# A change to a kernel

A Trainium2 kernel in raw Bass. Each change is traced through the code before it is run; then its result is given, and at the end why.

## The inputs

From the reference program:

~~~python
kernel_name = 'mk_prb_d1_jaxref_r4_48e697'
_drawn_inputs = setup_inputs
def setup_inputs(seed: int=0):
    np.random.seed(seed)
    _w = jnp.asarray
    def _L0_attn_setup():
        import jax, jax.numpy as jnp
        import numpy as np
        B, N, D = (4, 1024, 256)
        H, F = (16, 128)
        HD = D // H
        key = jax.random.key(seed)
        k1, k2, k3, k4, k5 = jax.random.split(key, 5)
        x = jax.random.normal(k1, (B, N, D), dtype=jnp.float32)
        W_qkv = jax.random.normal(k2, (3 * D, D), dtype=jnp.float32) * np.sqrt(2.0 / D)
        proj = jax.random.normal(k3, (H, HD, F), dtype=jnp.float32) / np.sqrt(HD)
        W_out = jax.random.normal(k4, (D, D), dtype=jnp.float32) * np.sqrt(2.0 / D)
        b_out = jnp.zeros((D,), dtype=jnp.float32)
        return {'x': x, 'W_qkv': W_qkv, 'proj': proj, 'W_out': W_out, 'b_out': b_out}
    _L0_attn_in = _L0_attn_setup()
    def _L0_ffn_setup():
        import jax, jax.numpy as jnp
        import numpy as np
        from jax import lax
        D = 256
        H = 1024
        E = 8
        TOPK = 2
        key = jax.random.key(seed)
        ks = jax.random.split(key, 7)
        s = 0.02
        return {'x': jax.random.normal(ks[0], (2, 512, D), dtype=jnp.float32), 'W1': jax.random.normal(ks[1], (E, D, H), dtype=jnp.float32) * s, 'b1': jnp.zeros((E, H), dtype=jnp.float32), 'W2': jax.random.normal(ks[2], (E, H, D), dtype=jnp.float32) * s, 'b2': jnp.zeros((E, D), dtype=jnp.float32), 'Wr': jax.random.normal(ks[3], (D, E), dtype=jnp.float32) * s, 'br': jnp.zeros((E,), dtype=jnp.float32)}
    _L0_ffn_in = _L0_ffn_setup()
    _d = {'L0_attn_x': _L0_attn_in['x'], 'L0_attn_W_qkv': _L0_attn_in['W_qkv'], 'L0_attn_proj': _L0_attn_in['proj'], 'L0_attn_W_out': _L0_attn_in['W_out'], 'L0_attn_b_out': _L0_attn_in['b_out'], 'L0_ffn_W1': _L0_ffn_in['W1'], 'L0_ffn_b1': _L0_ffn_in['b1'], 'L0_ffn_W2': _L0_ffn_in['W2'], 'L0_ffn_b2': _L0_ffn_in['b2'], 'L0_ffn_Wr': _L0_ffn_in['Wr'], 'L0_ffn_br': _L0_ffn_in['br']}
    _x0 = _d['L0_attn_x']
    _d['L0_attn_x'] = jax.random.normal(jax.random.fold_in(jax.random.key(seed), 1), (8, 512, 256), dtype=_x0.dtype)
    del _x0
    return _d
def setup_inputs(seed=0):
    import zlib
    import numpy as np
    out = dict(_drawn_inputs(seed))
    spreads = {'L0_attn_b_out': (0.0, 0.1),
     'L0_ffn_b1': (0.0, 0.319),
     'L0_ffn_b2': (0.0, 0.1),
     'L0_ffn_br': (0.0, 0.1)}
    factors = {'L0_attn_proj': 3.951}
    for name, (base, spread) in spreads.items():
        noise = np.random.default_rng([zlib.crc32(name.encode()), seed]).standard_normal(out[name].shape)
        drawn = base * np.exp(spread * noise) if base else spread * noise
        out[name] = jnp.asarray(drawn.astype(out[name].dtype))
    for name, factor in factors.items():
        out[name] = (out[name] * factor).astype(out[name].dtype)
    return out
~~~

## The kernel

This version passes the check below. Parts that the changes do not touch are left out, as marked.

~~~python
import concourse.bass as bass
from concourse import mybir
F32 = mybir.dt.float32
F32R = mybir.dt.float32r
BF16 = mybir.dt.bfloat16
I32 = mybir.dt.int32
U32 = mybir.dt.uint32
ACT = mybir.ActivationFunctionType
ALU = mybir.AluOpType
AX_X = mybir.AxisListType.X
P = 128
NB, NTOK, D = 8, 512, 256
TOKENS = NB * NTOK
HEADS, HD, FEAT = 16, 16, 128
KT = D // P
NT = NTOK // P
E, HID = 8, 1024
MT = HID // P
T = 256
SUB = T // P
CAP = TOKENS + T
ROWW = 272
W_COL, TOK_COL = D, D + E
SKIP = E * CAP
EPS = 1e-5
QKVR = 3 * D + E
PAIRS = HEADS // 2
SROWS = 97
C_ID, C_TRI, C_SLOT, C_TOK, C_PAD, C_SEL = 0, 128, 256, 288, 320, 324
C_END = C_SEL + 256
def constants():
# ... lines 32 to 36 left out
    c[:, C_SLOT:C_SLOT + NT * E] = np.tile(np.arange(E) * CAP - SKIP, NT)
# ... lines 38 to 43 left out
def build(nc, x, W_qkv, proj, W_out, b_out, W1, b1, W2, b2, Wr, br, consts, out):
    xg = nc.dram_tensor("xg", (E * CAP, ROWW), F32, kind="Internal").ap()
# ... lines 46 to 48 left out
    def sb_at(name, shape, dt, offset):
        return nc.alloc_sbuf_tensor_at(name, shape, dt, offset=offset)
    def sb(name, shape, dt):
        n = 2 if dt == BF16 else 4
        for s in shape[1:]:
            n *= s
        at = place[0]
        place[0] += (n + 63) // 64 * 64
        assert place[0] <= nc.sbuf_usable_end, (name, place[0])
        return sb_at(name, shape, dt, at)
# ... lines 59 to 65 left out
    counts = sb("counts", [1, 8, 16], F32)
    counts_i = sb("counts_i", [1, 4, 16], I32)
# ... lines 68 to 135 left out
    KB = 1024
# ... lines 137 to 155 left out
    def bank(name):
        return nc.alloc_psum_tensor(name, [P, 512], F32)
    F = [bank(f"F{i}") for i in range(4)]
    WK = [bank(f"WK{i}") for i in range(2)]
    NUM, DEN = bank("NUM"), bank("DEN")
    QK_BANK = [WK[0], WK[1], NUM, WK[0]]
    V_BANK = [WK[0], WK[1], NUM, WK[0]]
    SPREAD_BANK = [WK[1], NUM]
    PROJ_BANK = [NUM, WK[0]]
    STATE, POS = WK[1], WK[1]
    W_BANK = [[F[0], F[1]], [F[2], NUM]]
    KV = DEN
# ... lines 168 to 173 left out
    s_fill = sem("s_fill")
# ... lines 175 to 226 left out
    step = sem("step")
# ... lines 228 to 240 left out
    y_full = sem("y_full")
# ... lines 242 to 247 left out
    PIECES, PIECE = 4, 1024
    WO_DMAS = 4
    PRAW_DMAS = 6
    STACK_INC = 16 * 12
    SENT_INC = 16 * NT * 2
    MORE_INC = 16 * NT * (E - 2)
    def wait(eng, s, n):
        if not isinstance(n, int) or n > 0:
            eng.wait_ge(s, n)
    def stack(sp, dst, src, parts, done):
        for r in range(4):
            for part in parts:
                sp.dma_start(dst[32 * part:32 * part + 32, r:PAIRS:4, :].bitcast(F32),
                              src[32 * r:32 * r + 32, :, :].bitcast(F32)).then_inc(done, 16)
# ... lines 262 to 264 left out
    def _(sp):
# ... lines 266 to 283 left out
        def load_x(b):
            wait(sp, xn_rdy, b)
            sp.dma_start(xin[:, :, :], x_rows[b]).then_inc(x_ld, 16)
        def load_xres(b):
            sp.wait_ge(o_rdy, 2 * b + 2)
            sp.dma_start(xres[:, :, :], x_rows[b]).then_inc(xres_ld, 16)
        def stack_k(b):
            sp.wait_ge(qkh_rdy, 4 * b + 2)
            wait(sp, f_full, 32 * b - 16)
            stack(sp, Sk, kdh, (0, 2), sk_ld)
            sp.wait_ge(qkl_rdy, 4 * b + 2)
            stack(sp, Sk, kdl, (1,), sk_ld)
        def stack_q(b):
            sp.wait_ge(qkh_rdy, 4 * b + 4)
            wait(sp, f_full, 32 * b)
            stack(sp, Sq, qdh, (0, 2), sq_ld)
            sp.wait_ge(qkl_rdy, 4 * b + 4)
            stack(sp, Sq, qdl, (1,), sq_ld)
        def store_o(b):
            sp.wait_ge(o_rdy, 2 * b + 4)
            sp.dma_start(out_rows[b], o_sb[:, :, :]).then_inc(row_st, 16)
        load_x(1)
        sp.dma_start(b2bc[:, :], b2.rearrange("e d -> (e d)").partition_broadcast(P)).then_inc(b2_ld, 16)
        sp.wait_ge(s_fill, 1)
        stack_k(0)
        stack_q(0)
# ... lines 310 to 323 left out
        def load_raw(e):
            sp.dma_start(wraw[:, 0:2048], W1[e].rearrange("(k p) h -> p k h", p=P)).then_inc(raw_ld, 16)
            sp.dma_start(wraw[:, 2048:4096], W2[e].rearrange("(m p) d -> p m d", p=P)).then_inc(raw_ld, 16)
# ... lines 327 to 335 left out
        def load_rows(g, first):
            sp.wait_ge(grow_free, g + 1)
            sp.dma_start(grow[:, :, :],
                         xg[bass.ds(first, T), :].rearrange("(s p) c -> p s c", p=P)).then_inc(grow_ld, 16)
        def row_of(e, t):
            return nc.s_assert_within(t * T + e * CAP, 0, E * CAP - T,
                                      skip_runtime_bounds_check_because="a list has at most TOKENS rows")
        def tiles_of(e):
            first = sp.value_load(counts_i[0:1, 1, bass.ds(e, 1)], min_val=0, max_val=E * TOKENS // T)
            end = sp.value_load(counts_i[0:1, 1, bass.ds(e + 1, 1)], min_val=1, max_val=E * TOKENS // T)
            return first, end
        def first_rows(e):
            first, _ = tiles_of(e)
            load_rows(first, e * CAP)
        def other_rows(e):
            first, end = tiles_of(e)
            with sp.If(first + 1 < end):
                with sp.Fori(first + 1, end) as g:
                    load_rows(g, row_of(e, g - first))
# ... lines 355 to 373 left out
    def _(pe):
        def mm3(dst, wh_, wl_, mh_, ml_, first, last):
            nc.tensor.matmul(dst, wh_, mh_, start=first, stop=False)
            nc.tensor.matmul(dst, wh_, ml_, start=False, stop=False)
            return nc.tensor.matmul(dst, wl_, mh_, start=False, stop=last)
        def weights_T():
            pe.wait_ge(s_cst, 16)
            pe.wait_ge(s_w, 32)
            for k in range(KT):
                for c in range(6):
                    last = nc.tensor.transpose(W_BANK[k][c // 4][:, c % 4 * P:(c % 4 + 1) * P],
                                               wnat[:, c, k * P:(k + 1) * P], ident)
                last.then_inc(s_wT, 1)
        def weights_out_T():
            pe.wait_ge(s_b, 32)
            nc.tensor.transpose(DEN[:, 0:E * MT], b1nat[:, :], cst[0:E * MT, C_ID:C_ID + E * MT])
            pe.wait_ge(s_wo, 16 * WO_DMAS)
            for k in range(KT):
                for c in range(2):
                    last = nc.tensor.transpose(F[3][:, k * D + c * P:k * D + (c + 1) * P],
                                               wnat[:, 6 + c, k * P:(k + 1) * P], ident)
            last.then_inc(s_woT, 1)
        def tokens_T(b, k):
            pe.wait_ge(xn_rdy, b + 1)
            for n in range(NT):
                last = nc.tensor.transpose(WK[k][:, n * P:(n + 1) * P], xn[:, n, k * P:(k + 1) * P], ident)
            last.then_inc(xT_full, 1)
        def qk_group(b, i):
            pe.wait_ge(xtl_rdy, 2 * b + 2)
            col = (D, D + P, 0, P)[i]
            for k in range(KT):
                last = mm3(QK_BANK[i][:, :], WTh[:, k, col:col + P], WTl[:, k, col:col + P],
                           xTh[:, k, :], xTl[:, k, :], k == 0, k == KT - 1)
            last.then_inc(qk_full, 1)
        def v_logits(b, n):
            if n == 0:
                pe.wait_ge(qkl_rdy, 4 * b + 4)
            if n == 3:
                pe.wait_ge(v_rdy, NT * b + 1)
            tok = slice(n * P, (n + 1) * P)
            for k in range(KT):
                last = mm3(V_BANK[n][:, 0:D + E], xTh[:, k, tok], xTl[:, k, tok],
                           WTh[:, k, 2 * D:QKVR], WTl[:, k, 2 * D:QKVR], k == 0, k == KT - 1)
            last.then_inc(v_full, 1)
        def prefix(b):
            pe.wait_ge(mask_rdy, b + 1)
            nc.tensor.matmul(POS[:, 0:NT * E], tri[:, :], mskb[:, :, :], start=True, stop=False)
            nc.tensor.matmul(POS[:, 0:NT * E], ones[:, :], cumb[:, :, :], start=False, stop=True)
            nc.tensor.matmul(POS[:, NT * E:NT * E + NT], ones[:, :], tie[:, :],
                             start=True, stop=True).then_inc(pos_full, 1)
        def unit(b, u):
            wait(pe, feat, 32 * b + u - 3)
# ... lines 426 to 440 left out
        def kv(b, n):
            pe.wait_ge(feat, 32 * b + 4 * n + 4)
            if n == 0:
                pe.wait_ge(v_rdy, NT * b + NT)
                wait(pe, den_read, b)
            for c in range(4):
                for j in range(4):
                    h = 4 * c + j
                    last = nc.tensor.matmul(KV[32 * j:32 * j + 32, c * P:(c + 1) * P], vext[:, n, h, :],
                                            kp[:, n % 2, h * FEAT:(h + 1) * FEAT],
                                            start=n == 0 and c == 0, stop=n == NT - 1, skip_group_check=True)
            last.then_inc(kv_done, 1)
        def state_T(b):
            pe.wait_ge(kv_rdy, b + 1)
            for c in range(4):
                last = nc.tensor.transpose(STATE[:, c * P:(c + 1) * P], kv_sb[:, c * P:(c + 1) * P], ident)
            last.then_inc(state_full, 1)
        def attn_wait(b, g, s):
            if s == 0:
                pe.wait_ge(state_rdy, b + 1)
            pe.wait_ge(feat, 32 * b + 20 + 8 * g + 4 * s)
        def attn_den(b, g, s):
            attn_wait(b, g, s)
            for j in range(4):
                h = 8 * g + 4 * s + j
                last = nc.tensor.matmul(DEN[32 * j:32 * j + 32, :], den_w[:, h, :], qp[:, h, :],
                                        start=g == 0 and s == 0, stop=g == 1 and s == 1,
                                        skip_group_check=True)
            if g == 1 and s == 1:
                last.then_inc(den_done, 1)
        def attn_num(b, g, s):
            attn_wait(b, g, s)
            if s == 0:
                wait(pe, num_rdy, 2 * b + g)
            for j in range(4):
                h = 8 * g + 4 * s + j
                last = nc.tensor.matmul(NUM[32 * j:32 * j + 32, :], num_w[:, h, :], qp[:, h, :],
                                        start=s == 0, stop=s == 1)
            if s == 1:
                last.then_inc(attn_done, 1)
        def spread(b, g):
            pe.wait_ge(rec_rdy, b + 1)
            nc.tensor.matmul(SPREAD_BANK[g][:, :], cst[:, C_SEL + P * g:C_SEL + P * (g + 1)], rec_sb[:, :],
                             start=True, stop=True).then_inc(spread_full, 1)
        def project(b, i):
            pe.wait_ge(atl_rdy, 2 * b + 2)
            for n in range(2):
                tok = slice((2 * i + n) * P, (2 * i + n + 1) * P)
                for g in range(2):
                    last = mm3(PROJ_BANK[i][:, n * D:(n + 1) * D], ath[:, g, tok], atl[:, g, tok],
                               WOh[:, g, :], WOl[:, g, :], g == 0, g == 1)
            last.then_inc(proj_full, 1)
        def rows_T(g):
            pe.wait_ge(grow_ld, 16 * g + 16)
            pe.wait_ge(grow_free, g + 1)
            for k in range(KT):
                for s in range(SUB):
                    last = nc.tensor.transpose(WK[0][:, k * T + s * P:k * T + (s + 1) * P],
                                               grow[:, s, k * P:(k + 1) * P], ident)
            last.then_inc(gx_full, 1)
        def iteration(b, first=False, last=False):
            for u in range(32):
                unit(b, u)
# ... lines 504 to 517 left out
                if u == 9:
                    pe.wait_ge(pos_read, b + 1)
                    if not last:
                        tokens_T(b + 1, 1)
                    else:
                        pe.wait_ge(tot_rdy, 1)
                        nc.tensor.matmul(POS[:, 0:E], ones[:, :], totb[:, :],
                                         start=True, stop=True).then_inc(pos_full, 1)
                if u == 11:
                    kv(b, 1)
# ... lines 528 to 539 left out
                if u == 17 and not first:
                    if not last:
                        pe.wait_ge(qkl_rdy, 4 * b + 6)
                    else:
                        pe.wait_ge(pos_read, b + 2)
                    spread(b - 1, 0)
                if u == 18 and not first:
                    if not last:
                        pe.wait_ge(qkl_rdy, 4 * b + 7)
                    else:
                        pe.wait_ge(num_rdy, 2 * b)
                    spread(b - 1, 1)
# ... lines 552 to 565 left out
                if u == 23:
                    if not last:
                        pe.wait_ge(v_rdy, NT * b + 6)
                    else:
                        pe.wait_ge(at_rdy, 2 * b - 1)
                    state_T(b)
                if u == 24 and not first:
                    if not last:
                        pe.wait_ge(v_rdy, NT * b + 7)
                    else:
                        pe.wait_ge(at_rdy, 2 * b)
                    project(b - 1, 0)
                if u == 25 and not first:
                    if not last:
                        pe.wait_ge(v_rdy, NT * b + 8)
                    else:
                        pe.wait_ge(o_rdy, 2 * b)
                    project(b - 1, 1)
                if u == 27:
                    if first:
                        pe.wait_ge(v_rdy, NT * b + 7)
                    else:
                        pe.wait_ge(o_rdy, 2 * b + 1)
                    attn_num(b, 0, 0)
                if u == 26:
                    attn_den(b, 0, 0)
                if u == 28:
                    attn_den(b, 0, 1)
                if u == 29:
                    attn_num(b, 0, 1)
                if u == 30:
                    if not last:
                        pe.wait_ge(state_rdy, b + 1)
                        prefix(b + 1)
                    else:
                        pe.wait_ge(o_rdy, 2 * b + 2)
                        rows_T(0)
        weights_T()
        for k in range(KT):
            tokens_T(0, k)
        weights_out_T()
        pe.wait_ge(s_setup, 1)
        for i in range(4):
            if i == 3:
                pe.wait_ge(qkl_rdy, 1)
            qk_group(0, i)
        for n in range(NT):
            v_logits(0, n)
        pe.wait_ge(v_rdy, 2)
        prefix(0)
        pe.wait_ge(s_stack, 1)
        iteration(0, first=True)
        with pe.Fori(1, NB - 1) as b:
            iteration(b)
        iteration(NB - 1, last=True)
        def ffn1(g, w, m):
            w1 = [t[w][:, 0:2048].rearrange("p (k h) -> p k h", k=KT) for t in (wh, wl)]
            hid = slice(m * P, (m + 1) * P)
            pe.wait_ge(gelu, MT * g + m + 1)
            for k in range(KT):
                last = mm3(F[m % 4][:, 0:T], w1[0][:, k, hid], w1[1][:, k, hid],
                           gxh[:, k, :], gxl[:, k, :], k == 0, k == KT - 1)
            last.then_inc(h_full, 1)
        def ffn2(g, w, s):
            w2 = [t[w][:, 2048:4096].rearrange("p (m d) -> p m d", m=MT) for t in (wh, wl)]
            pe.wait_ge(y_read, SUB * g + s + 1)
            row = slice(s * P, (s + 1) * P)
            for m in range(MT):
                if s == 0 and m % 2 == 0:
                    pe.wait_ge(hl_rdy, 4 + 4 * g + m // 2 + 1)
                last = mm3((NUM, DEN)[s][:, 0:D], hh[:, m, row], hl[:, m, row],
                           w2[0][:, m, :], w2[1][:, m, :], m == 0, m == MT - 1)
            last.then_inc(y_full, 1)
        def tile(g, e, w):
            pe.wait_ge(w_rdy, e + 1)
            pe.wait_ge(grow_free, g + 2)
            for m in range(MT):
                ffn1(g, w, m)
            rows_T(g + 1)
            for s in range(SUB):
                ffn2(g, w, s)
        attn_den(NB - 1, 1, 0)
        pe.sem_inc(y_full, SUB)
        pe.wait_ge(w_rdy, 1)
        pe.wait_ge(grow_free, 2)
        for m in range(MT):
            if m < 4:
                pe.wait_ge(feat, 32 * NB - 3 + m)
            ffn1(0, 0, m)
            if m == 1:
                attn_den(NB - 1, 1, 1)
                attn_num(NB - 1, 1, 0)
                attn_num(NB - 1, 1, 1)
            if m == 4:
                pe.wait_ge(state_rdy, NB)
                spread(NB - 1, 0)
                pe.wait_ge(num_rdy, 2 * NB)
                spread(NB - 1, 1)
            if m == 6:
                pe.wait_ge(at_rdy, 2 * NB)
                project(NB - 1, 0)
                project(NB - 1, 1)
        pe.wait_ge(o_rdy, 2 * NB + 2)
        rows_T(1)
        for s in range(SUB):
            ffn2(0, 0, s)
        def tiles_of(e):
            first = pe.value_load(counts_i[0:1, 1, bass.ds(e, 1)], min_val=0, max_val=E * TOKENS // T)
            end = pe.value_load(counts_i[0:1, 1, bass.ds(e + 1, 1)], min_val=1, max_val=E * TOKENS // T)
            return first, end
        def expert(e, w):
            first, end = tiles_of(e)
            with pe.Fori(first, end) as g:
                tile(g, e, w)
        _, end = tiles_of(0)
        with pe.If(end > 1):
            with pe.Fori(1, end) as g:
                tile(g, 0, 0)
        with pe.Fori(0, E // 2 - 1) as i:
            expert(2 * i + 1, 1)
            expert(2 * i + 2, 0)
        expert(E - 1, 1)
    @block.scalar
    def _(act):
        A = nc.scalar.activation
        def weights_qkv_hi():
            A(WTh[:, :, 3 * D:QKVR], wr_nat[:, :, :], ACT.Copy)
            for k in range(KT):
                act.wait_ge(s_wT, k + 1)
                for c in (0, 4):
                    last = A(WTh[:, k, c * P:min(c + 4, 6) * P], W_BANK[k][c // 4][:, 0:min(4, 6 - c) * P], ACT.Copy)
            last.then_inc(s_wTh, 1)
        def projections_hi():
            act.wait_ge(s_praw, 16 * PRAW_DMAS)
            A(phi[64:96, :, :], praw[64:96, :, :], ACT.Copy).then_inc(s_wTh, 1)
        def weights_out_hi():
            act.wait_ge(s_woT, 1)
            A(WOh[:, :, :], F[3][:, :].rearrange("p (k d) -> p k d", k=KT), ACT.Copy).then_inc(s_wTh, 1)
        def tokens_hi(b, k):
            act.wait_ge(xT_full, 2 * b + k + 1)
            A(xTh[:, k, :], WK[k][:, :], ACT.Copy).then_inc(xth_rdy, 1)
        def qk_hi(b, i):
            act.wait_ge(qk_full, 4 * b + i + 1)
            if i % 2 == 0:
                wait(act, (sk_ld, sq_ld)[i // 2], STACK_INC * b)
            A((kdh, qdh)[i // 2][:, i % 2, :], QK_BANK[i][:, :], ACT.Copy).then_inc(qkh_rdy, 1)
        def v_copy(b, n):
            act.wait_ge(v_full, NT * b + n + 1)
            if n == 0:
                wait(act, dlt_rdy, b)
                wait(act, kv_done, NT * b)
            A(lraw[:, n, :], V_BANK[n][:, D:D + E], ACT.Copy).then_inc(lraw_rdy, 1)
            A(vext[:, n, :, 0:HD], V_BANK[n][:, 0:D].rearrange("p (h d) -> p h d", d=HD),
              ACT.Copy).then_inc(v_rdy, 1)
        def route(b):
            act.wait_ge(dlt_rdy, b + 1)
            A(ex[:, :, :], dlt[:, :, :], ACT.Exp).then_inc(ex_rdy, 1)
        def relu(b, u):
            f = 32 * b + u
            act.wait_ge(f_full, f + 1)
            wait(act, feat, f - 3)
            A(e_ring[:, u % 4, :], F[u % 4][:, :], ACT.Relu, bias=1.0, scale=-1.0).then_inc(relu_done, 1)
        def exp(b, u):
            act.wait_ge(relu_done, 32 * b + u + 1)
            A(e_ring[:, u % 4, :], e_ring[:, u % 4, :], ACT.Exp, scale=-1.0).then_inc(exp_done, 1)
        def at_hi(b, g):
            act.wait_ge(at_rdy, 2 * b + g + 1)
            A(ath[:, g, :], at[:, g, :], ACT.Copy).then_inc(ath_rdy, 1)
        def copy_num(b, g):
            act.wait_ge(attn_done, 2 * b + g + 1)
            wait(act, at_rdy, 2 * (b - 1) + g + 1)
            A(num_sb[:, g, :], NUM[:, :], ACT.Copy).then_inc(num_rdy, 1)
        def state(b):
            act.wait_ge(state_full, b + 1)
            wait(act, attn_done, 2 * b)
            st = STATE[:, :].rearrange("p (h c) -> p h c", c=32)
            for s in range(2):
                A(num_w[:, :, :].rearrange("p (g s j) c -> p g s j c", s=2, j=4)[:, :, s, :, 16 * s:16 * s + HD],
                  st.rearrange("p (g s j) c -> p g s j c", s=2, j=4)[:, :, s, :, 0:HD], ACT.Copy)
            for c in range(4):
                last = A(den_w[:, 4 * c:4 * c + 4, c:c + 1], st[:, 4 * c:4 * c + 4, HD:HD + 1], ACT.Copy)
            last.then_inc(state_rdy, 1)
        def rows_hi(g):
            act.wait_ge(gx_full, g + 1)
            A(gxh[:, :, :], WK[0][:, :].rearrange("p (k t) -> p k t", k=KT), ACT.Copy).then_inc(gxh_rdy, 1)
        def iteration(b, first=False, last=False):
            relu(b, 0)
            for u in range(32):
                if u < 31:
                    relu(b, u + 1)
                exp(b, u)
                if u == 5 and not first:
                    copy_num(b - 1, 1)
                if u in (6, 8) and not last:
                    tokens_hi(b + 1, (u - 6) // 2)
                if 11 <= u < 15 and not last:
                    qk_hi(b + 1, u - 11)
                if u in (17, 18) and not first:
                    at_hi(b - 1, u - 17)
                if 18 <= u < 22 and not last:
                    v_copy(b + 1, u - 18)
                if u == 22:
                    state(b)
                if last and 20 <= u < 24:
                    weights_hi(0, 0, u - 20)
                if u == 27 and not last:
                    route(b + 1)
                if u == 30 and last:
                    rows_hi(0)
                if u == 30:
                    copy_num(b, 0)
        def weights_hi(e, w, c):
            if c == 0:
                act.wait_ge(raw_ld, 32 * e + 32)
                if isinstance(e, int) and e == 0:
                    act.wait_ge(kv_done, NT * NB)
            cols = slice(c * PIECE, (c + 1) * PIECE)
            A(wh[w][:, cols], wraw[:, cols], ACT.Copy).then_inc(wh_rdy, 1)
        act.wait_ge(s_fill, 1)
        act.wait_ge(s_w, 32)
        weights_qkv_hi()
        for k in range(KT):
            tokens_hi(0, k)
        projections_hi()
        qk_hi(0, 0)
        qk_hi(0, 1)
        qk_hi(0, 2)
        qk_hi(0, 3)
        weights_out_hi()
        for n in range(NT):
            v_copy(0, n)
        route(0)
        iteration(0, first=True)
        with act.Fori(1, NB - 1) as b:
            iteration(b)
        iteration(NB - 1, last=True)
        def hidden(g, w, q):
            act.wait_ge(hl_rdy, 4 * g + q + 1)
            for m in (2 * q, 2 * q + 1):
                act.wait_ge(h_full, MT * g + m + 1)
                A(h32[:, m, :], F[m % 4][:, 0:T], ACT.Gelu, bias=b1c[:, w, m:m + 1]).then_inc(gelu, 1)
            if q == 0:
                act.wait_ge(y_full, SUB * g + SUB)
            act.wait_ge(gelu, 4 + MT * g + 2 * q + 2)
            A(hh[:, 2 * q:2 * q + 2, :], h32[:, 2 * q:2 * q + 2, :], ACT.Copy).then_inc(hh_rdy, 1)
        def tile(g, e, w, next_weights=False):
            act.wait_ge(w_rdy, e + 1)
            for q in range(MT // 2):
                hidden(g, w, q)
            rows_hi(g + 1)
            if next_weights:
                for c in range(PIECES):
                    weights_hi(e + 1, 1 - w, c)
        act.sem_inc(gelu, 4)
        act.wait_ge(w_rdy, 1)
        hidden(0, 0, 0)
        copy_num(NB - 1, 1)
        hidden(0, 0, 1)
        for g in range(2):
            at_hi(NB - 1, g)
        hidden(0, 0, 2)
        hidden(0, 0, 3)
        rows_hi(1)
        act.wait_ge(o_rdy, 2 * NB + 2)
        act.dma_start(out_rows[NB - 1], o_sb[:, :, :]).then_inc(row_st, 16)
        for c in range(PIECES):
            weights_hi(1, 1, c)
        def first_tile(e, w, next_weights=True):
            first = act.value_load(counts_i[0:1, 1, bass.ds(e, 1)], min_val=0, max_val=E * TOKENS // T)
            tile(first, e, w, next_weights)
        def other_tiles(e, w):
            first = act.value_load(counts_i[0:1, 1, bass.ds(e, 1)], min_val=0, max_val=E * TOKENS // T)
            end = act.value_load(counts_i[0:1, 1, bass.ds(e + 1, 1)], min_val=1, max_val=E * TOKENS // T)
            with act.If(first + 1 < end):
                with act.Fori(first + 1, end) as g:
                    tile(g, e, w)
        with act.Fori(0, E // 2 - 1) as i:
            other_tiles(2 * i, 0)
            first_tile(2 * i + 1, 1)
            other_tiles(2 * i + 1, 1)
            first_tile(2 * i + 2, 0)
        other_tiles(E - 2, 0)
        first_tile(E - 1, 1, next_weights=False)
        other_tiles(E - 1, 1)
    @block.vector
    def _(dve):
        V = nc.vector
        chain = [0, 0]
        def link(ins):
            ins.then_inc(step, 1)
            chain[1] += 1
        def join():
            dve.wait_ge(step, chain[0] + chain[1])
        def f32(t):
            return t.bitcast(F32)
        V.memset(cum[:, :, :], 0.0)
        link(V.memset(zrows[:, :, :], 0.0))
        V.memset(ones[:, :], 1.0)
        V.memset(counts[:, :, :], 0.0)
        join()
        def weights_qkv_lo():
            dve.wait_ge(s_cst, 16)
            V.tensor_copy(tri[:, :], cst[:, C_TRI:C_TRI + P])
            V.tensor_copy(zrows[:, :, TOK_COL], cst[:, C_PAD:C_PAD + SUB])
            dve.wait_ge(s_wTh, 1)
            for k in range(KT):
# ... lines 872 to 877 left out
        def stack_projections():
            dve.wait_ge(s_praw, 16 * PRAW_DMAS)
            V.tensor_copy(stacked_proj[0:64, :, :], praw[0:64, :, :])
            dve.wait_ge(s_wTh, 2)
            V.tensor_tensor(stacked_proj[64:96, :, :], praw[64:96, :, :], f32(phi[64:96, :, :]), ALU.subtract)
            dve.wait_ge(s_fill, 1)
            V.tensor_copy(stacked_proj[96:97, :, :], praw[96:97, :, :])
        def weights_out_lo():
            dve.wait_ge(s_wTh, 3)
            V.tensor_tensor(WOl[:, :, :], F[3][:, :].rearrange("p (k d) -> p k d", k=KT), f32(WOh[:, :, :]), ALU.subtract)
            V.tensor_copy(b1T[:, :], DEN[:, 0:E * MT]).then_inc(s_stack, 1)
        def norm_stats(b, lo, hi):
            dve.wait_ge(x_ld, 16 * b + 16)
            for n in range(lo, hi):
                last = V.bn_stats(stats[:, n, :], xin[:, n, :])
            link(last)
        def norm_var(b):
            for n in range(NT):
                last = V.bn_aggr(mv[:, n, :], stats[:, n, :])
            link(last)
        def norm_guess(b):
            join()
            link(V.tensor_scalar(var[:, :], mv[:, :, 1], EPS, None, ALU.add))
            join()
            link(V.tensor_scalar(rbits[:, :], var[:, :].bitcast(I32), 1, None, ALU.logical_shift_right))
            join()
            link(V.tensor_scalar(rs[:, 0, :].bitcast(I32), rbits[:, :], -1.0, float(0x5F3759DF), ALU.mult, ALU.add))
        def norm_newton(b, i):
            y, z = rs[:, i % 2, :], rs[:, 1 - i % 2, :]
            join()
            link(V.tensor_tensor(rtmp[:, 0, :], y, y, ALU.mult))
            join()
            link(V.scalar_tensor_tensor(rtmp[:, 1, :], rtmp[:, 0, :], -0.5, var[:, :], ALU.mult, ALU.mult))
            join()
            link(V.scalar_tensor_tensor(z, rtmp[:, 1, :], 1.5, y, ALU.add, ALU.mult))
        def norm_rows(b, lo, hi):
            if lo == 0:
                join()
                wait(dve, rows_rdy, b)
            for n in range(lo, hi):
                last = V.tensor_scalar(xn[:, n, :], xin[:, n, :], mv[:, n, 0:1], rs[:, 1, n:n + 1],
                                       ALU.subtract, ALU.mult)
            if hi == NT:
                last.then_inc(xn_rdy, 1)
        def tokens_lo(b, k):
            dve.wait_ge(xth_rdy, 2 * b + k + 1)
            V.tensor_tensor(xTl[:, k, :], WK[k][:, :], f32(xTh[:, k, :]), ALU.subtract).then_inc(xtl_rdy, 1)
        def qk_lo(b, i):
            hi, lo = ((kdh, kdl), (qdh, qdl))[i // 2]
            dve.wait_ge(qkh_rdy, 4 * b + i + 1)
            V.tensor_tensor(lo[:, i % 2, :], QK_BANK[i][:, :], f32(hi[:, i % 2, :]), ALU.subtract).then_inc(qkl_rdy, 1)
        def route_top(b):
            dve.wait_ge(lraw_rdy, NT * b + NT)
            link(V.tensor_tensor(lg[:, :, :], lraw[:, :, :], br_bc[:, :].unsqueeze(1).to_broadcast([P, NT, E]), ALU.add))
            join()
            V.tensor_copy(cum[:, 0, :], cum[:, NT, :])
            for n in range(NT):
                last = V.max(top8[:, n, :], lg[:, n, :])
            link(last)
        def route_mask(b):
            join()
            V.tensor_tensor(dlt[:, :, :], lg[:, :, :], top8[:, :, 0:1].to_broadcast([P, NT, E]), ALU.subtract).then_inc(dlt_rdy, 1)
            link(V.tensor_tensor(msk[:, :, :], lg[:, :, :], top8[:, :, 1:2].to_broadcast([P, NT, E]), ALU.is_ge))
            join()
            V.tensor_copy(mskb[:, :, :], msk[:, :, :])
            V.tensor_tensor(tie[:, :], top8[:, :, 2], top8[:, :, 1], ALU.is_ge)
        def route_count(b):
            for n in range(NT):
                link(V.tensor_tensor(cum[:, n + 1, :], cum[:, n, :], msk[:, n, :], ALU.add))
                join()
            V.tensor_copy(cumb[:, :, :], cum[:, 0:NT, :]).then_inc(mask_rdy, 1)
        def route_weights(b):
            dve.wait_ge(ex_rdy, b + 1)
            link(V.tensor_tensor(exm[:, :, :], ex[:, :, :], msk[:, :, :], ALU.mult))
            join()
            link(V.tensor_reduce(esum[:, :], exm[:, :, :], AX_X, ALU.add))
            join()
            link(V.reciprocal(erec[:, :], esum[:, :]))
        def slots_of(b):
            dve.wait_ge(pos_full, b + 1)
            V.tensor_tensor(slotf[:, 0, :], POS[:, 0:NT * E], cst[:, C_SLOT:C_SLOT + NT * E], ALU.add)
            V.tensor_reduce(tied, POS[0:1, NT * E:NT * E + NT], AX_X, ALU.add).then_inc(pos_read, 1)
            dve.wait_ge(pos_read, b + 1)
            join()
            link(V.scalar_tensor_tensor(slotf[:, 1, :], slotf[:, 0, :], -1.0, msk[:, :, :].rearrange("p n e -> p (n e)"),
                                        ALU.mult, ALU.mult))
            wait(dve, sent, SENT_INC * b)
            V.tensor_tensor(rows[:, :, W_COL:W_COL + E], exm[:, :, :],
                            erec[:, :].unsqueeze(2).to_broadcast([P, NT, E]), ALU.mult)
            join()
            V.tensor_copy(tied_i, tied)
            for n in range(NT):
                last = V.max(ordered[:, n, :], slotf[:, 1, n * E:(n + 1) * E])
            link(last)
            V.tensor_copy(rows[:, :, TOK_COL], cst[:, bass.ds(C_TOK + NT * b, NT)])
            join()
            V.tensor_scalar(slots[:, :], slotf[:, 0, :], -1.0, float(SKIP),
                            ALU.mult, ALU.add).then_inc(slot_rdy, 1)
        def features(b, u):
            f = 32 * b + u
            dve.wait_ge(exp_done, f + 1)
            if u < 16:
                n, c = u // 4, u % 4
                dst = kp[:, n % 2, c * 512:(c + 1) * 512]
                if c == 0:
                    wait(dve, kv_done, NT * b + n - 1)
            else:
                h = u - 16
                dst = qp[:, h, :]
# ... lines 987 to 989 left out
        def denominators(b):
            dve.wait_ge(den_done, b + 1)
            V.tensor_scalar(den_sb[:, :], DEN[:, :], 1e-8, None, ALU.add).then_inc(den_read, 1)
        def reciprocals(b, q):
            dve.wait_ge(den_read, b + 1)
            cols = slice(q * P, (q + 1) * P)
            last = V.reciprocal(rec_sb[:, cols], den_sb[:, cols])
            if q == 3:
                last.then_inc(rec_rdy, 1)
        def normalise(b, g):
            dve.wait_ge(num_rdy, 2 * b + g + 1)
            dve.wait_ge(spread_full, 2 * b + g + 1)
            V.tensor_tensor(at[:, g, :], num_sb[:, g, :], SPREAD_BANK[g][:, :], ALU.mult).then_inc(at_rdy, 1)
        def copy_state(b):
            dve.wait_ge(kv_done, NT * b + NT)
            V.tensor_copy(kv_sb[:, :], KV[:, :]).then_inc(kv_rdy, 1)
        def residual(b, i):
            if i == 0:
                dve.wait_ge(xres_rdy, b + 1)
                wait(dve, row_st, 16 * b)
            dve.wait_ge(proj_full, 2 * b + i + 1)
            V.tensor_tensor(o_sb[:, 2 * i:2 * i + 2, :], PROJ_BANK[i][:, :].rearrange("p (n d) -> p n d", d=D),
                            xres[:, 2 * i:2 * i + 2, :], ALU.add).then_inc(o_rdy, 1)
        def rows_lo(g):
            dve.wait_ge(grow_ld, 16 * g + 16)
            V.tensor_copy(wnext[:, :, :], grow[:, :, W_COL:W_COL + E])
            V.tensor_copy(inext[:, :], grow[:, :, TOK_COL])
            dve.wait_ge(gxh_rdy, g + 1)
            V.tensor_tensor(gxl[:, :, :], WK[0][:, :].rearrange("p (k t) -> p k t", k=KT),
                            f32(gxh[:, :, :]), ALU.subtract).then_inc(grow_free, 1)
        def iteration(b, first=False, ahead=True, last=False):
            for u in range(32):
                if u == 23:
                    join()
                features(b, u)
                if u == 18:
                    copy_state(b)
                if not last:
                    if u in (0, 1):
                        norm_newton(b + 1, u + 1)
                    if u == 2:
                        norm_rows(b + 1, 0, 2)
                    if u == 3:
                        norm_rows(b + 1, 2, 4)
                    if u in (6, 8):
                        tokens_lo(b + 1, (u - 6) // 2)
                    if 11 <= u < 15:
                        qk_lo(b + 1, u - 11)
                    if u == 22:
                        route_top(b + 1)
                    if u == 25:
                        route_mask(b + 1)
                    if u == 26:
                        route_count(b + 1)
                    if u == 28:
                        route_weights(b + 1)
                    if u == 30:
                        slots_of(b + 1)
                    if ahead:
                        if u in (20, 21):
                            norm_stats(b + 2, 2 * (u - 20), 2 * (u - 20) + 2)
                        if u == 23:
                            norm_var(b + 2)
                        if u == 24:
                            norm_guess(b + 2)
                        if u == 27:
                            norm_newton(b + 2, 0)
                elif u == 0:
                    V.tensor_copy(totb[:, :], cum[:, NT, :]).then_inc(tot_rdy, 1)
                    dve.sem_inc(grow_free, 1)
                elif u == 12:
                    token_counts()
                elif 21 <= u < 25:
                    weights_lo(0, 0, u - 21)
                elif u == 30:
                    rows_lo(0)
                if not first:
                    if u == 4:
                        denominators(b - 1)
                    if u in (5, 7, 9, 10):
                        reciprocals(b - 1, (5, 7, 9, 10).index(u))
                    if u in (16, 17):
                        normalise(b - 1, u - 16)
                    if u in (23, 24):
                        residual(b - 1, u - 23)
        def weights_lo(e, w, c):
            cols = slice(c * PIECE, (c + 1) * PIECE)
            if c == PIECES - 1:
                V.tensor_copy(b1c[:, w, :], b1T[:, bass.ds(e * MT, MT)])
            dve.wait_ge(wh_rdy, PIECES * e + c + 1)
            last = V.tensor_tensor(wl[w][:, cols], wraw[:, cols], f32(wh[w][:, cols]), ALU.subtract)
            if c == PIECES - 1:
                last.then_inc(w_rdy, 1)
        def token_counts():
            dve.wait_ge(pos_full, NB + 1)
            cnt, tiles_, first_ = counts[0:1, 0, 0:E], counts[0:1, 1, 0:E], counts[0:1, 2, :]
            V.tensor_copy(cnt, POS[0:1, 0:E]).then_inc(pos_read, 1)
            dve.wait_ge(pos_read, NB + 1)
            V.tensor_copy(counts_i[0:1, 0, 0:E], cnt)
            link(V.tensor_scalar(counts_i[0:1, 2, 0:E], cnt, float(T - 1), None, ALU.add))
            join()
            link(V.tensor_scalar(counts_i[0:1, 3, 0:E], counts_i[0:1, 2, 0:E], T.bit_length() - 1, None, ALU.logical_shift_right))
            join()
            link(V.tensor_scalar(tiles_, counts_i[0:1, 3, 0:E], 1.0, None, ALU.max))
            for e in range(E):
                join()
                link(V.tensor_tensor(first_[:, e + 1:e + 2], first_[:, e:e + 1], tiles_[:, e:e + 1], ALU.add))
            join()
            V.tensor_copy(counts_i[0:1, 1, 0:E + 1], first_[:, 0:E + 1]).then_inc(route_rdy, 1)
        dve.sem_inc(o_rdy, 2)
        norm_stats(0, 0, NT)
        join()
        norm_var(0)
        norm_guess(0)
        for i in range(3):
            norm_newton(0, i)
        norm_rows(0, 0, NT)
        weights_qkv_lo()
        for k in range(KT):
            tokens_lo(0, k)
        stack_projections()
        for i in range(4):
            qk_lo(0, i)
        weights_out_lo()
        dve.wait_ge(s_b, 32)
        route_top(0)
        route_mask(0)
        route_count(0)
        route_weights(0)
        slots_of(0)
        norm_stats(1, 0, NT)
        join()
        norm_var(1)
        norm_guess(1)
        norm_newton(1, 0)
        before = chain[1]
        chain[:] = before, 0
        iteration(0, first=True)
        batch_steps = chain[1]
        with dve.Fori(1, NB - 2) as b:
            chain[:] = before + b * batch_steps, 0
            iteration(b)
        assert chain[1] == batch_steps
        chain[:] = before + (NB - 2) * batch_steps, 0
        iteration(NB - 2, ahead=False)
        iteration(NB - 1, last=True)
        def hidden_lo(g, q):
            dve.wait_ge(hh_rdy, 4 * g + q + 1)
            V.tensor_tensor(hl[:, 2 * q:2 * q + 2, :], h32[:, 2 * q:2 * q + 2, :],
                            f32(hh[:, 2 * q:2 * q + 2, :]), ALU.subtract).then_inc(hl_rdy, 1)
        def next_rows(g, e):
            dve.wait_ge(sums, SUB * g + SUB)
            V.tensor_copy(icur[:, :, 0], inext[:, :])
            V.tensor_copy(wcur[:, :, :], wnext[:, :, bass.ds(e, 1)]).then_inc(gx_cur, 1)
            dve.wait_ge(gx_cur, g + 1)
            rows_lo(g + 1)
        def outputs(g, e, s):
            dve.wait_ge(y_full, SUB + SUB * g + s + 1)
            V.tensor_tensor(ytmp[:, s, :], (NUM, DEN)[s][:, 0:D], b2bc[:, bass.ds(e * D, D)], ALU.add).then_inc(y_read, 1)
            dve.wait_ge(y_read, SUB + SUB * g + s + 1)
            V.tensor_scalar(ysb[:, s, :], ytmp[:, s, :], wcur[:, s, :], None, ALU.mult).then_inc(y_rdy, 1)
        def finish(g, e, w, next_weights):
            next_rows(g, e)
            for s in range(SUB):
                if next_weights:
                    weights_lo(e + 1, 1 - w, s)
                outputs(g, e, s)
            if next_weights:
                for c in range(SUB, PIECES):
                    weights_lo(e + 1, 1 - w, c)
        def tile(g, e, w, next_weights=False):
            for q in range(MT // 2):
                hidden_lo(g, q)
            finish(g, e, w, next_weights)
        dve.sem_inc(hl_rdy, 4)
        denominators(NB - 1)
        for q in range(4):
            reciprocals(NB - 1, q)
            if q == 1:
                hidden_lo(0, 0)
# ... lines 1170 to 1173 left out
        for i in range(2):
            residual(NB - 1, i)
        dve.sem_inc(y_read, SUB)
        hidden_lo(0, 3)
        dve.wait_ge(b2_ld, 16)
        finish(0, 0, 0, True)
        def first_tile(e, w, next_weights=True):
            first = dve.value_load(counts_i[0:1, 1, bass.ds(e, 1)], min_val=0, max_val=E * TOKENS // T)
            tile(first, e, w, next_weights)
        def other_tiles(e, w):
            first = dve.value_load(counts_i[0:1, 1, bass.ds(e, 1)], min_val=0, max_val=E * TOKENS // T)
            end = dve.value_load(counts_i[0:1, 1, bass.ds(e + 1, 1)], min_val=1, max_val=E * TOKENS // T)
            with dve.If(first + 1 < end):
                with dve.Fori(first + 1, end) as g:
                    tile(g, e, w)
        with dve.Fori(0, E // 2 - 1) as i:
            other_tiles(2 * i, 0)
            first_tile(2 * i + 1, 1)
            other_tiles(2 * i + 1, 1)
            first_tile(2 * i + 2, 0)
        other_tiles(E - 2, 0)
        first_tile(E - 1, 1, next_weights=False)
        other_tiles(E - 1, 1)
    @block.gpsimd
    def _(pool):
        last_row = pool.to_reg(E * CAP - 1)
        last_token = pool.to_reg(TOKENS + T - 1)
        batches = pool.alloc_register("batches")
        pool.reg_mov(batches, 1)
# ... lines 1203 to 1214 left out
        pool.wait_ge(s_praw, 16 * PRAW_DMAS)
        nc.gpsimd.memset(praw[96:97, :, :], 1.0).then_inc(s_fill, 1)
        pool.wait_ge(s_fill, 1)
        def add_bias(b):
            pool.wait_ge(xres_ld, 16 * b + 32)
            nc.gpsimd.tensor_tensor(xres[:, :, :], xres[:, :, :],
                                    bo_bc[:, :].unsqueeze(1).to_broadcast([P, NT, D]), ALU.add).then_inc(xres_rdy, 1)
        def copy_rows(b):
            wait(pool, sent, SENT_INC * b)
            pool.wait_ge(xn_rdy, copies)
            pool.reg_add(copies, copies, 1)
            nc.gpsimd.tensor_copy(rows[:, :, 0:D], xn[:, :, :]).then_inc(rows_rdy, 1)
        def send(b):
            def send_to(ranks, done):
                for n in range(NT):
                    for r in ranks:
                        k = n * E + r
                        pool.indirect_dma_start(xg, bass.IndirectOffsetOnAxis(slots[:, k:k + 1], 0), rows[:, n, :], None,
                                                bounds_check=last_row, oob_is_err=False).then_inc(done, 16)
            pool.wait_ge(rows_rdy, b + 1)
            pool.wait_ge(slot_rdy, batches)
            pool.reg_add(batches, batches, 1)
            more = pool.value_load(tied_i, min_val=0, max_val=NTOK)
            with pool.If(more > 0):
                send_to(range(2, E), sent_more)
                pool.wait_ge(sent_more, more_sent)
                pool.reg_add(more_sent, more_sent, MORE_INC)
            send_to(range(2), sent)
        def at_lo(b, g):
            pool.wait_ge(ath_rdy, 2 * b + g + 1)
            nc.gpsimd.tensor_tensor(atl[:, g, :], at[:, g, :], ath[:, g, :].bitcast(F32), ALU.subtract).then_inc(atl_rdy, 1)
        copy_rows(0)
        send(0)
        copy_rows(1)
        with pool.Fori(1, NB - 1) as b:
            send(b)
            add_bias(b - 1)
# ... lines 1252 to 1259 left out
        pool.wait_ge(route_rdy, 1)
        total = pool.value_load(counts_i[0:1, 1, E:E + 1], min_val=E, max_val=E * TOKENS // T)
        pool.wait_ge(row_st, 16 * NB)
        pool.wait_ge(pad_st, 16 * (E + 1))
        pool.sem_inc(sums, SUB)
        parts = pool.alloc_register("parts")
        pool.reg_mov(parts, 1)
        with pool.Fori(0, total) as g:
            for s in range(SUB):
                pool.wait_ge(y_rdy, parts)
                pool.reg_add(parts, parts, 1)
                pool.indirect_dma_start(out, bass.IndirectOffsetOnAxis(icur[:, s, :], 0), ysb[:, s, :], None,
                                        bounds_check=last_token, compute_op=ALU.add).then_inc(added, 16)
                pool.wait_ge(added, 32 * g + 16 * (s + 1))
                pool.sem_inc(sums, 1)
        pool.sem_inc(all_added, 1)
    block_ctx.__exit__(None, None, None)
INPUTS = ["L0_attn_x", "L0_attn_W_qkv", "L0_attn_proj", "L0_attn_W_out", "L0_attn_b_out", "L0_ffn_W1",
          "L0_ffn_b1", "L0_ffn_W2", "L0_ffn_b2", "L0_ffn_Wr", "L0_ffn_br"]
def kernel(**inputs):
    import numpy as np
    import concourse.bacc as bacc
    from concourse import mybir as _mybir
    from concourse.bass_utils import run_bass_kernel_spmd
    nc = bacc.Bacc("TRN2", target_bir_lowering=False, num_devices=1)
    arrays = {name: np.ascontiguousarray(inputs[name]) for name in INPUTS}
    arrays["constants"] = constants()
    args = [nc.dram_tensor(n, a.shape, _mybir.dt.from_np(a.dtype), kind="ExternalInput").ap() for n, a in arrays.items()]
    out = nc.dram_tensor("out", (TOKENS + T, D), F32, kind="ExternalOutput").ap()
# ... lines 1289 to 1292 left out
~~~

## The check

Each version is built for the chip and then run in the instruction-level simulator with its race detector on. The run must end, and the outputs must be finite and agree with the reference within bounds. A version can fail by a data race, a semaphore race, a deadlock, NaN or inf, wrong values, a read of memory that it has not written, or a refusal by the build. The simulator fills memory that was never written with NaN and refuses most reads of bytes that still belong to an earlier tile. The race detector takes semaphore waits and drains, with what follows from them, as order. Queue order serves between TensorE's matmuls and transposes, except in the row-tile case below; on another engine it does not order a compute instruction's write after an earlier compute instruction's read, whatever the distance. It also counts as data races, when nothing orders them, two engines on one PSUM bank and 32-partition quadrant, reads included; two matmuls from different row tiles of one tiling mode into one bank and quadrant; and two Pool instructions in which different Q7 cores both read or both write the same 16 partitions, the cores being counted from each operand's start partition. A wait on an engine's compute instruction covers its earlier compute instructions. Most reads of SBUF or PSUM bytes last written under another tensor's name are refused, padding included.

## Change 1, to the kernel above

~~~diff
--- before.py
+++ after.py
@@ -626,7 +626,7 @@
                 last = mm3(F[m % 4][:, 0:T], w1[0][:, k, hid], w1[1][:, k, hid],
                            gxh[:, k, :], gxl[:, k, :], k == 0, k == KT - 1)
             last.then_inc(h_full, 1)
-        def ffn2(g, w, s):
+        def ffn2(g, w, s, banks=1):
             w2 = [t[w][:, 2048:4096].rearrange("p (m d) -> p m d", m=MT) for t in (wh, wl)]
             pe.wait_ge(y_read, SUB * g + s + 1)
             row = slice(s * P, (s + 1) * P)
@@ -635,15 +635,16 @@
                     pe.wait_ge(hl_rdy, 4 + 4 * g + m // 2 + 1)
                 last = mm3((NUM, DEN)[s][:, 0:D], hh[:, m, row], hl[:, m, row],
                            w2[0][:, m, :], w2[1][:, m, :], m == 0, m == MT - 1)
-            last.then_inc(y_full, 1)
-        def tile(g, e, w):
+            last.then_inc(y_full, banks)
+        def tile(g, e, w, half=False):
             pe.wait_ge(w_rdy, e + 1)
             pe.wait_ge(grow_free, g + 2)
             for m in range(MT):
                 ffn1(g, w, m)
             rows_T(g + 1)
-            for s in range(SUB):
-                ffn2(g, w, s)
+            ffn2(g, w, 0, banks=2 if half else 1)
+            if not half:
+                ffn2(g, w, 1)
         attn_den(NB - 1, 1, 0)
         pe.sem_inc(y_full, SUB)
         pe.wait_ge(w_rdy, 1)
@@ -671,16 +672,25 @@
             ffn2(0, 0, s)
         def tiles_of(e):
             first = pe.value_load(counts_i[0:1, 1, bass.ds(e, 1)], min_val=0, max_val=E * TOKENS // T)
+            full = pe.value_load(counts_i[0:1, 2, bass.ds(e, 1)], min_val=0, max_val=E * TOKENS // T)
             end = pe.value_load(counts_i[0:1, 1, bass.ds(e + 1, 1)], min_val=1, max_val=E * TOKENS // T)
-            return first, end
+            return first, full, end
+        def half_tile(e, w, full, end):
+            with pe.If(full < end):
+                with pe.Fori(full, end) as g:
+                    tile(g, e, w, half=True)
         def expert(e, w):
-            first, end = tiles_of(e)
-            with pe.Fori(first, end) as g:
-                tile(g, e, w)
-        _, end = tiles_of(0)
+            first, full, end = tiles_of(e)
+            with pe.If(first < full):
+                with pe.Fori(first, full) as g:
+                    tile(g, e, w)
+            half_tile(e, w, full, end)
+        _, full, end = tiles_of(0)
+        with pe.If(full > 1):
+            with pe.Fori(1, full) as g:
+                tile(g, 0, 0)
         with pe.If(end > 1):
-            with pe.Fori(1, end) as g:
-                tile(g, 0, 0)
+            half_tile(0, 0, full, end)
         with pe.Fori(0, E // 2 - 1) as i:
             expert(2 * i + 1, 1)
             expert(2 * i + 2, 0)
@@ -781,7 +791,6 @@
                     act.wait_ge(kv_done, NT * NB)
             cols = slice(c * PIECE, (c + 1) * PIECE)
             A(wh[w][:, cols], wraw[:, cols], ACT.Copy).then_inc(wh_rdy, 1)
-        act.wait_ge(s_fill, 1)
         act.wait_ge(s_w, 32)
         weights_qkv_hi()
         for k in range(KT):
@@ -792,6 +801,7 @@
         qk_hi(0, 2)
         qk_hi(0, 3)
         weights_out_hi()
+        act.wait_ge(s_fill, 1)
         for n in range(NT):
             v_copy(0, n)
         route(0)
@@ -1083,18 +1093,25 @@
         def token_counts():
             dve.wait_ge(pos_full, NB + 1)
             cnt, tiles_, first_ = counts[0:1, 0, 0:E], counts[0:1, 1, 0:E], counts[0:1, 2, :]
+            full_ = counts[0:1, 3, 0:E]
+            shift = T.bit_length() - 1
             V.tensor_copy(cnt, POS[0:1, 0:E]).then_inc(pos_read, 1)
             dve.wait_ge(pos_read, NB + 1)
             V.tensor_copy(counts_i[0:1, 0, 0:E], cnt)
+            V.tensor_scalar(counts_i[0:1, 1, 0:E], cnt, float(T // 2 - 1), None, ALU.add)
             link(V.tensor_scalar(counts_i[0:1, 2, 0:E], cnt, float(T - 1), None, ALU.add))
             join()
-            link(V.tensor_scalar(counts_i[0:1, 3, 0:E], counts_i[0:1, 2, 0:E], T.bit_length() - 1, None, ALU.logical_shift_right))
-            join()
+            link(V.tensor_scalar(counts_i[0:1, 3, 0:E], counts_i[0:1, 2, 0:E], shift, None, ALU.logical_shift_right))
+            join()
+            link(V.tensor_scalar(counts_i[0:1, 2, 0:E], counts_i[0:1, 1, 0:E], shift, None, ALU.logical_shift_right))
             link(V.tensor_scalar(tiles_, counts_i[0:1, 3, 0:E], 1.0, None, ALU.max))
             for e in range(E):
                 join()
                 link(V.tensor_tensor(first_[:, e + 1:e + 2], first_[:, e:e + 1], tiles_[:, e:e + 1], ALU.add))
             join()
+            link(V.tensor_tensor(full_, first_[:, 0:E], counts_i[0:1, 2, 0:E], ALU.add))
+            join()
+            V.tensor_copy(counts_i[0:1, 2, 0:E], full_)
             V.tensor_copy(counts_i[0:1, 1, 0:E + 1], first_[:, 0:E + 1]).then_inc(route_rdy, 1)
         dve.sem_inc(o_rdy, 2)
         norm_stats(0, 0, NT)
@@ -1111,17 +1128,17 @@
         for i in range(4):
             qk_lo(0, i)
         weights_out_lo()
+        norm_stats(1, 0, NT)
+        join()
+        norm_var(1)
+        norm_guess(1)
+        norm_newton(1, 0)
         dve.wait_ge(s_b, 32)
         route_top(0)
         route_mask(0)
         route_count(0)
         route_weights(0)
         slots_of(0)
-        norm_stats(1, 0, NT)
-        join()
-        norm_var(1)
-        norm_guess(1)
-        norm_newton(1, 0)
         before = chain[1]
         chain[:] = before, 0
         iteration(0, first=True)
~~~

### Trace

1. Hunks in order.
 - `ffn2` gets `banks` and ends in `then_inc(y_full, banks)`.
 - PE `tile` gets `half`: only `ffn2(g, w, 0)`, adding 2 to `y_full`, so DEN is not written.
 - PE `tiles_of` also loads `counts_i[0:1, 2, e]` as `full`; loops split into `[first, full)` and `[full, end)`.
 - ACT's `wait_ge(s_fill, 1)` moves from its start to before `v_copy(0, 0)`.
 - `token_counts` computes `full_` in `counts` row 3 and `counts_i` rows 1 and 2.
 - DVE's batch-1 norm prologue moves ahead of `route_top(0)`.

2. Tile split by numbers. Tiles are `max(1, (cnt+255)>>8)`, full is `first + ((cnt+127)>>8)`.
 - cnt 0: 1 tile, 0 full.
 - cnt 128: 1 and 0.
 - cnt 129: 1 and 1.
 - cnt 256: 1 and 1.
 - cnt 257: 2 and 1.
 - cnt 1024: 4 and 4.
 Full is always `end` or `end - 1`, so the half loop runs zero times or once. Live rows in a half tile number at most 128, which is exactly `row` for s=0.
 Expert 0 runs tile 0 in full in the straight code. With end=1 and full=0 the guard `If(end > 1)` skips it. With end=2 and full=1, `full > 1` is false and the half loop runs g=1. With end=3 and full=3, g=1,2 run full. No tile is lost or doubled.

3. Does `y_full` still count right? It starts with `pe.sem_inc(y_full, SUB)` = 2. Before tile g it is 2+2g. A half tile takes it to 4+2g in one step, on the last matmul of s=0. DVE waits for 2+2g+1 and 2+2g+2, both met. ACT's `hidden(g+1)` waits for `SUB*(g+1)+SUB` = 2g+4, which arrives only once all reads of `hh` and `hl` are over. PE is the sole incrementer, so no wait can be met by a foreign increment.

4. Bank reuse. `y_read` starts at 2 and each `outputs` adds 1. The half tile's NUM write waits for 2g+1, meaning `outputs(g-1, 0)` has read NUM. Could the skipped `y_read >= 2g+2` wait matter? It protects DEN, which this tile does not write. Next full tile g+1 waits for 2g+4 before DEN, which includes `outputs(g, 1)`. DVE's read of DEN in the half tile follows a `y_full` wait that covers all earlier PE writes to DEN. No conflict on NUM or DEN.

5. What does `outputs(g, e, 1)` compute in a half tile? It reads the DEN product of the last full tile. At the earliest this is `ffn2(0, 0, 1)`, so the bytes are written, under the name DEN, and finite. It adds b2 and multiplies by `wcur[:, 1, :]`. Rows at 128 and above are past the count. They come from the pad stores awaited by `pad_st, 16 * (E + 1)`, built from `zrows`, zero except for `TOK_COL` holding the `C_PAD` tokens. Finite times zero is zero, sent to padding rows of `out`. The pad store lines and part of `constants` are left out, but the passing code already handles padding rows, whose y before the weight is non-zero, since b1 and b2 are non-zero.

6. Weight buffers: ACT's `weights_hi(e+1, 1-w, c)` follows `rows_hi(g+1)`, whose `gx_full` wait covers the previous expert's `ffn2` matmuls, half or full. The shorter tile removes reads only.

7. Is an increment of 2 on a matmul legal? The Trainium skill's overview says DMA semaphores increment by 16 and compute semaphores by 1. That leaves a question over `then_inc(y_full, 2)`. `pe.sem_inc(y_full, SUB)` already adds 2, though from the sequencer rather than from an engine instruction. No printed line decides whether the builder takes 2 on a matmul; the increment is at the instruction's completion either way. This remains a build risk, not a finding.

8. `token_counts` on DVE, by hazard.
 - `cnt` is ready through `wait_ge(pos_read, NB + 1)`.
 - Row 1 gets cnt+127 and row 2 gets cnt+255; the link on the second covers the first, then `join()`.
 - Row 3 is shifted from row 2, then `join()`; only then is row 2 overwritten from row 1. The write after read is closed by that join.
 - `tiles_` reads row 3, joined. The new link and the `tiles_` link are both counted by the next join.
 - `full_` reads `first_` and row 2 after a join, and the copy into row 2 comes after another join. The final copy into row 1 comes long after the shift read it.
 - Values are at most 4096+255, exact in fp32. `full_` mixes fp32 and int32 inputs in a tensor op, which the engine converts on load.
 `counts` has 8 rows, so row 3 exists. The definitions of `tied` and `tied_i` are left out. If `tied` sits in row 3, its last read is in `slots_of(NB - 1)`, followed by joins, well before u=12 of the last iteration.

9. PE reads row 2 in `tiles_of`. It has passed `wait_ge(w_rdy, 1)`, incremented by `weights_lo(0, 0, 3)` at u=24, after `token_counts` at u=12. That wait covers the earlier DVE copies. Bounds: `full` lies in 0..128, within `max_val` 128.

10. Step count: the extra links fall in `iteration(NB - 1, last=True)` only, so `batch_steps` and its assert are untouched.

11. ACT before `s_fill`: it writes WTh, xTh, `phi[64:96]`, kdh, qdh, WOh, and reads `wr_nat`, `praw[64:96]`, W_BANK, WK, NUM, F[3]. Gates are `s_w`, `s_wT`, `s_praw`, `xT_full`, `qk_full`, `s_woT`. The visible fill is `praw[96:97]`, another partition. Earlier Pool fills are left out. The buffers with unwritten parts that ACT completes are vext (column past HD), num_w and den_w; vext is first written in `v_copy(0, 0)`, now directly behind the wait, and the other two in `state(0)`. DVE and SP keep their own `s_fill` waits, so they never leaned on ACT's.

12. Moved norm block. `norm_stats(1)` waits for `x_ld >= 32`. `load_x(1)` needs `xn_rdy >= 1`, given by `norm_rows(0)`, and precedes SP's `s_fill` wait and stacks, so no cycle with routing appears.
 Can `norm_var(1)` overwrite `mv`, or `norm_newton(1, 0)` overwrite `rs[:, 1]`, while `norm_rows(0)` reads them? The `join()` after the linked `norm_stats(1)` covers the earlier reads. `stats` was read by `norm_var(0)`, joined in `norm_guess(0)`. Route code touches none of these. The number of links before `before = chain[1]` is equal. `norm_newton(1, 1)` at u=0 joins first, and its input `rs[:, 1]` survives. In having newton 0 before `slots_of`, the new order matches the steady one, where newton 0 is at u=27 and `slots_of` at u=30.

13. Forecast. No race, lost tile or wrong count was found. The riskiest new access is DVE's read of DEN in a half tile: ordering is closed by PE's `then_inc(y_full, banks)` with 2, and the value by the zero weight in `wcur`. The remaining doubts are the matmul increment of 2 and the unseen Pool fills. A pass is the likely result.

Verdict before the run: it passes the check (chance of passing: 82 in 100).

### Result

The version passed the check.

## Why change 1 passed

A near version failed with a data race:

~~~text
RaceCondition: Single-core race (core 0)
WRITE(counts_i_56) without proper synchronization with prior op READ(counts_i_56) which is DVE instruction #797, but this WRITE is only synchronized with DVE instructions through #796.
Prior Instruction I-5735 : DVE TensorScalarPtr wait:S[step]>=216 out=[dt.int32@counts_i_56_set+48:[[64, 1], [1, 8]]] in=[dt.int32@counts_i_56_set+32:[[64, 1], [1, 8]], 8] op0=AluOpType.logical_shift_right reverse0=False op1=AluOpType.bypass reverse1=False apply_transpose=False is_tensor_scalar_addr=False is_scalar_tensor_tensor=False is_tensor_tensor_scan=False negate_second_output=False 
[cut]
~~~

From that version to this one:

~~~diff
--- before.py
+++ after.py
@@ -627,5 +627,5 @@
                            gxh[:, k, :], gxl[:, k, :], k == 0, k == KT - 1)
             last.then_inc(h_full, 1)
-        def ffn2(g, w, s):
+        def ffn2(g, w, s, banks=1):
             w2 = [t[w][:, 2048:4096].rearrange("p (m d) -> p m d", m=MT) for t in (wh, wl)]
             pe.wait_ge(y_read, SUB * g + s + 1)
@@ -636,5 +636,5 @@
                 last = mm3((NUM, DEN)[s][:, 0:D], hh[:, m, row], hl[:, m, row],
                            w2[0][:, m, :], w2[1][:, m, :], m == 0, m == MT - 1)
-            last.then_inc(y_full, 1)
+            last.then_inc(y_full, banks)
         def tile(g, e, w, half=False):
             pe.wait_ge(w_rdy, e + 1)
@@ -643,8 +643,6 @@
                 ffn1(g, w, m)
             rows_T(g + 1)
-            ffn2(g, w, 0)
-            if half:
-                pe.sem_inc(y_full, 1)
-            else:
+            ffn2(g, w, 0, banks=2 if half else 1)
+            if not half:
                 ffn2(g, w, 1)
         attn_den(NB - 1, 1, 0)
@@ -1104,7 +1102,7 @@
             link(V.tensor_scalar(counts_i[0:1, 2, 0:E], cnt, float(T - 1), None, ALU.add))
             join()
-            V.tensor_scalar(counts_i[0:1, 3, 0:E], counts_i[0:1, 2, 0:E], shift, None, ALU.logical_shift_right)
+            link(V.tensor_scalar(counts_i[0:1, 3, 0:E], counts_i[0:1, 2, 0:E], shift, None, ALU.logical_shift_right))
+            join()
             link(V.tensor_scalar(counts_i[0:1, 2, 0:E], counts_i[0:1, 1, 0:E], shift, None, ALU.logical_shift_right))
-            join()
             link(V.tensor_scalar(tiles_, counts_i[0:1, 3, 0:E], 1.0, None, ALU.max))
             for e in range(E):
~~~

The tightest place is `counts_i` row 2 in `token_counts`. It first holds cnt+255, is read by the shift into row 3, and is then overwritten by the shift of row 1. Here the row-3 shift is inside `link(...)` and a `join()` stands before the row-2 write, so that write waits for the read to finish.

The near version left the row-3 shift unlinked and placed the `join()` after the row-2 write. Its message names that reader: DVE instruction #797, `logical_shift_right`, in at `+32` (row 2), out at `+48` (row 3), with `wait:S[step]>=216`. The write "is only synchronized with DVE instructions through #796". The writer's own line is cut; it is likely the next shift, which writes row 2. The deciding rule is the check's: outside TensorE, queue order does not order a compute instruction's write after an earlier compute instruction's read.

The other risk, a half tile skipping DEN, closes in numbers. `y_full` goes from 2+2g to 4+2g at the completion of the s=0 matmuls, which meets DVE's waits for 2g+3 and 2g+4. DEN holds finite older data, and the pad rows carry zero weight.

Whether the near version's order would harm a chip was not run. The Trainium skill's VectorE page measures same-engine read-after-write going stale.

The trace in hindsight. The forecast was right. Step 8 decided it: "only then is row 2 overwritten from row 1. The write after read is closed by that join", exactly the edge the near version lacked. Steps 3 and 4 recount correctly for `y_full` and `y_read`. The result settles step 7's doubt for the build and simulator: `then_inc(y_full, 2)` on a matmul is accepted. It also settles that moving ACT's `s_fill` wait passes the check, where step 11 rested on left-out Pool fills. Step 5 rested partly on left-out pad stores, and step 8's placing of `tied` was a guess.

To carry over. When a change reuses a scratch row on VectorE, list that row's earlier readers and check for each that it, or a later compute instruction of VectorE, is counted by a semaphore increment and waited for before the overwrite, not after it, or that an explicit drain stands before the overwrite.
